# A change to a kernel

A Trainium2 kernel in raw Bass for eight cores. Each change is traced through the code before it is run; then its result is given, and at the end why.

## The inputs

The reference program's inputs, by name, type and shape, before any split over the cores:

~~~text
L0_attn_x: float32 [1, 2048, 128]
L0_attn_theta_log: float32 [64]
L0_attn_nu_log: float32 [64]
L0_attn_gamma_log: float32 [64]
L0_attn_B_re: float32 [64, 128]
L0_attn_B_im: float32 [64, 128]
L0_attn_C_re: float32 [128, 64]
L0_attn_C_im: float32 [128, 64]
L0_attn_D: float32 [128]
L0_ffn_W_qkv: float32 [128, 384]
L0_ffn_b_qkv: float32 [384]
L0_ffn_W_gate: float32 [128, 8]
L0_ffn_b_gate: float32 [8]
L0_ffn_W_experts: float32 [8, 128, 128]
L0_ffn_b_experts: float32 [8, 128]
L1_attn_w_qkv: float32 [128, 3072]
L1_attn_w_out: float32 [1024, 128]
L1_ffn_W1: float32 [128, 512]
L1_ffn_b1: float32 [512]
L1_ffn_W2: float32 [512, 128]
L1_ffn_b2: float32 [128]
~~~

## The kernel

This version passes the check below. Parts that the changes do not touch are left out, as marked.

~~~python
from contextlib import ExitStack
import numpy as np
import concourse.bass as bass
import concourse.mybir as mybir
FP32 = mybir.dt.float32
BF16 = mybir.dt.bfloat16
I32 = mybir.dt.int32
ALU = mybir.AluOpType
ACT = mybir.ActivationFunctionType
AX = mybir.AxisListType
NCORES = 8
P = 128
S, D = 2048, 128
HALF = 16
GLOB = 64
OWN = (S - GLOB) // NCORES
WIN = HALF + OWN
NQ = GLOB + WIN
REST = S - WIN
NCOL = S + GLOB
CH = 512
NC = S // CH
# ... lines 23 to 27 left out
NE = 8
H0, HD0 = 16, 8
NP0 = H0 // 2
# ... lines 31 to 35 left out
BLOCKS = 2
BG = GLOB // NCORES // BLOCKS
BQ = OWN // BLOCKS
# ... lines 39 to 41 left out
GQ = GLOB + HALF
assert BG + BQ == P
TILES = [slice(0, P)] + [slice(GQ + BQ * b - BG, GQ + BQ * (b + 1)) for b in range(BLOCKS)]
QT = len(TILES)
NQP = QT * P
NEG = -1.0e30
BIG = 3.0e38
# ... lines 49 to 60 stand in the diff
KPS = 2
SPP = NT // KPS
NSTEP = NP0 * SPP
UNITS = [(kc, t) for kc in range(NC) for t in range(5)]
NU = len(UNITS)
# ... lines 66 to 78 stand in the diff
    EXTRA.setdefault(_s, []).append(_job)
def lay_out_jobs():
    groups = []
    for p in range(1, NP0):
        for kc in range(NC):
# ... lines 84 to 90 stand in the diff
        jobs.append(("scan", 0, n))
        if n == TURN_LAG:
            jobs.append(("turn_left", 0, 0))
    def next_group():
# ... lines 95 to 117 stand in the diff
JOBS, PRE, BESIDE = lay_out_jobs()
FIRST_SCAN = [job[0] for job in JOBS].index("scan")
LAST_SCAN = max(j for j, job in enumerate(JOBS) if job[0] == "scan")
SCALAR_KINDS = ("u",)
# ... lines 122 to 125 left out
def drains(j):
    return sum(drained_by(i) == drained_by(j) for i in range(j + 1))
# ... lines 128 to 130 left out
def job_index(kind, p, at=0):
    return JOBS.index((kind, p, at))
def build(nc):
    def dram(name, shape, dt=FP32, kind="ExternalInput"):
        return nc.dram_tensor(name, shape, dt, kind=kind).ap()
# ... lines 136 to 147 left out
    be_in = dram("be_in", [NE, D])
    wqkv1_in = dram("wqkv1_in", [D, 3 * H1 * HD1])
    wout_in = dram("wout_in", [H1 * HD1, D])
    W1_in = dram("W1_in", [D, NI * P])
    b1_in = dram("b1_in", [P, NI])
    W2_in = dram("W2_in", [NI * P, D])
    b2_in = dram("b2_in", [D])
# ... lines 155 to 161 stand in the diff
            return ctx.enter_context(nc.sbuf_tensor(name, shape, dt))
        def sem(name):
            return ctx.enter_context(nc.semaphore(name))
        x_res = sb("x_res", [P, QT, D])
        ident = sb("ident", [P, P])
        xqT = sb("xqT", [P, NQ])
        gate_sb = sb("gate_sb", [P, QT, D])
# ... lines 169 to 189 left out
        kop = cut(NP0 * S // 2).bitcast(BF16).rearrange("p (a n) -> p a n", a=NP0)
# ... lines 191 to 205 left out
        xT = sb("xT", [P, NCOL])
        partsK = sb("partsK", [P, 3, S], BF16)
        partsQ = sb("partsQ", [P, 3, NQ], BF16)
        qleft = sb("qleft", [P, 3, H0, NLEFT], BF16)
        blocks = sb("blocks", [P, H0], BF16)
        qop = sb("qop", [P, NP0, NQ], BF16)
        qneg = sb("qneg", [P, LEFT], BF16)
        NPROBS, NPT = 4, 3
# ... lines 214 to 221 stand in the diff
        w_in = sb("w_in", [P, NCOL])
        state = w_in
        NSLOT = 5
        p1 = rot_x[:, 0:NSLOT * 2 * KW].rearrange("p (s g n) -> p s g n", s=NSLOT, g=2)
        st_cos = sb("st_cos", [P, NQ])
        st_sin = sb("st_sin", [P, NQ])
        outT0 = sb("outT0", [P, 2, NQ])
# ... lines 229 to 232 left out
        prm = sb("prm", [P, 3])
# ... lines 234 to 244 left out
        wg_sb = sb("wg_sb", [P, NE])
        bg_all = sb("bg_all", [P, NE])
        we_sb = sb("we_sb", [P, NE, D])
        be_sb = sb("be_sb", [NE + 1, D])
        logits = sb("logits", [P, QT, NE])
        gmax = sb("gmax", [P, QT])
        gsum = sb("gsum", [P, QT])
        gates = sb("gates", [P, QT, NE])
# ... lines 253 to 255 left out
        combT = sb("combT", [NE + 1, NQP])
# ... lines 257 to 264 left out
        left_rows = sb("left_rows", [2, P], BF16)
# ... lines 266 to 269 left out
        ps = ctx.enter_context(nc.psum_tensor("ps", [P, 8, CH], FP32))
# ... lines 271 to 273 left out
        def ring(j):
            return ps[:, ring_bank(j), :]
        SCAN_BANKS = 3
        def scan_bank(n):
            return ps[:, n % SCAN_BANKS, :]
        consts_made = sem("consts_made")
        ident_made = sem("ident_made")
        av_zeroed = sem("av_zeroed")
        vst_ones = sem("vst_ones")
        rows_zeroed = sem("rows_zeroed")
# ... lines 284 to 289 stand in the diff
        x_loaded = [sem(f"x_loaded{g}") for g in range(NC)]
        xres_loaded = sem("xres_loaded")
        prm_loaded = sem("prm_loaded")
        w0_loaded = sem("w0_loaded")
        gw_loaded = sem("gw_loaded")
# ... lines 295 to 307 left out
        filled = sem("filled")
        act_drained = sem("act_drained")
        dve_drained = sem("dve_drained")
        xq_made = sem("xq_made")
        hi_done = sem("hi_done")
        mid_done = sem("mid_done")
        lo_done = sem("lo_done")
        qleft_made = sem("qleft_made")
        q_stored = sem("q_stored")
        q_loaded = sem("q_loaded")
        ones_loaded = sem("ones_loaded")
        k_loaded = [sem(f"k_loaded{p}") for p in range(NP0)]
        k_half_loaded = sem("k_half_loaded")
        left_loaded = sem("left_loaded")
        gate_steps = sem("gate_steps")
        gate_max = sem("gate_max")
        gexp_in = sem("gexp_in")
        gexp_done = sem("gexp_done")
# ... lines 326 to 333 left out
        ring_filled = sem("ring_filled")
        ring_drained = sem("ring_drained")
        scan_filled = sem("scan_filled")
        scan_copied = sem("scan_copied")
# ... lines 338 to 344 left out
        gate0_steps = sem("gate0_steps")
        stats1_done = sem("stats1_done")
        std1_done = sem("std1_done")
        rstd1_done = sem("rstd1_done")
# ... lines 349 to 359 stand in the diff
            nth[kind, c] = (n, seen[eng], b)
        drained = {"act": act_drained, "dve": dve_drained}
        def bank(kind, c):
            return ps[:, nth[kind, c][2], :]
        def before(n):
            same = [m for m in range(n) if pre[m][2] == pre[n][2]]
            return pre[same[-1]] if same else None
        XG = [list(range(0, 5))] + [list(range(4 * g + 1, 4 * g + 5)) for g in range(1, NC)]
        LEVELS = S.bit_length() - 1
        EARLY = (NP0 - 1) * 2 * HD0
# ... lines 370 to 380 stand in the diff
        def part_of(m, a):
            return partsQ[:, a, :] if m == 0 else partsK[:, 2 - a, CH * (m - 1):CH * m]
        def flat(a):
            return a[:, :, :].rearrange("p t d -> p (t d)")
        def layer0_sync(sp):
            for g in range(NC):
                sp.dma_start(x_sb[:, 4 * g + 1:4 * g + 5, :],
                             x_in[CH * g:CH * (g + 1), :].rearrange("(t p) d -> p t d", p=P))\
                  .then_inc(x_loaded[g], 16)
                if g == 0:
# ... lines 391 to 425 stand in the diff
            sp.wait_ge(filled, nth["xT", NC - 1][0] + 1)
            sp.dma_start(decay, keep_in.rearrange("(a n) -> a n", a=1).broadcast_to([P, NCOL])).then_inc(keep_loaded, 16)
            sp.dma_start(we_sb[:, :, :], we_in.rearrange("e d f -> d e f")).then_inc(moe_loaded, 16)
            sp.dma_start(be_sb[0:NE, :], be_in).then_inc(moe_loaded, 16)
            sp.dma_start(be_sb[NE:NE + 1, :], bv_in).then_inc(moe_loaded, 16)
            sp.dma_start(x_res[0:GLOB, 0, :], x_in[S:NCOL, :]).then_inc(xres_loaded, 16)
            for t, tokens in enumerate(TILES):
                first = max(tokens.start, GLOB)
# ... lines 434 to 439 left out
            sp.dma_start(b2_all[:, :], b2_in.rearrange("(a n) -> a n", a=1).broadcast_to([P, D])).then_inc(l1_loaded, 16)
# ... lines 441 to 445 left out
        def layer0_gpsimd(pool):
            pool.memset(ones[:, :], 1.0).then_inc(consts_made, 1)
# ... lines 448 to 454 left out
            pool.affine_select(out=lower[:, :, :], in_=lower[:, :, :], compare_op=ALU.is_gt, fill=0.0,
                               base=0, pattern=[[1, NE], [-1, NE]], channel_multiplier=0).then_inc(consts_made, 1)
            pool.affine_select(out=blocks[:, :], in_=blocks[:, :], compare_op=ALU.is_ge, fill=0.0,
                               base=0, pattern=[[-HD0, H0]], channel_multiplier=1).then_inc(consts_made, 1)
# ... lines 459 to 539 left out
        def layer0_scalar(act):
# ... lines 541 to 563 left out
            def high(m):
                kind, c, n = ("q", 0, NQ) if m == 0 else ("k", m - 1, CH)
                act.wait_ge(filled, nth[kind, c][0] + 1)
                act.activation(part_of(m, 0), bank(kind, c)[:, 0:n], ACT.Identity,
                               bias=bqk_col[:, min(m, 1):min(m, 1) + 1]).then_inc(hi_done, 1)
            def middle(m):
                n = NQ if m == 0 else CH
                act.wait_ge(dve_drained, nth["q", 0][1] if m == 0 else nth["k", m - 1][1])
                act.activation(part_of(m, 1), rest[:, m % 3, 0:n], ACT.Copy).then_inc(mid_done, 1)
# ... lines 573 to 584 left out
            def drain_u(j):
                c = JOBS[j][1]
                n = GLOB if c < 0 else CH
                act.wait_ge(ring_filled, j + 1)
                act.activation(rot_x[:, cols_of(c)], ring(j)[:, 0:n], ACT.Identity, scale=eprm[:, 2:3])\
                   .then_inc(ring_copied, 1)
            def copy_rows(j):
                p = JOBS[j][1]
                act.wait_ge(ring_filled, j + 1)
                act.activation(qop[64:64 + SHIFT, p, 0:LEFT], ring(j)[64:64 + SHIFT, 0:LEFT], ACT.Copy)\
                   .then_inc(rows_copied, 1)
            def drain_v(c):
                drain("v", c, vst[:, TPC * c:TPC * (c + 1), :, 0:HD0],
                      bank("v", c).rearrange("p (t h d) -> p t h d", h=H0, d=HD0))
# ... lines 599 to 613 stand in the diff
                if n >= SCAN_RING:
                    act.wait_ge(ring_drained, drains(scans[n - SCAN_RING]))
# ... lines 616 to 626 stand in the diff
                if p >= 2:
                    act.wait_ge(ring_filled, job_index("out", p - 2) + 1)
                act.activation(outT0[:, p % 2, 0:NQ], av_ps, ACT.Copy).then_inc(out_drained, 1)
            for s in range(NSTEP):
                if 0 <= s - DECAY_AT < NC + 1:
                    act.wait_ge(keep_loaded, 16)
                    cols = cols_of(s - DECAY_AT if s - DECAY_AT < NC else -1)
                    act.activation(decay[:, cols], decay[:, cols], ACT.Identity, scale=r_col[:, 0:1]).then_inc(decay_done, 1)
                p, kk = s // SPP, s % SPP
                if kk == 1 and p > 0:
                    drain_out(p - 1)
                for e in (2 * s, 2 * s + 1):
                    act.wait_ge(scores_ready, e + 1)
# ... lines 640 to 652 stand in the diff
            act.wait_ge(z_sum, 3)
            act.activation(ez[:, :, EARLY:D], attn_sb[:, :, EARLY:D], ACT.Exp, scale=-1.0).then_inc(z_exp, 1)
            act.wait_ge(stats1_done, 2 * QT + 1)
            act.activation(std[:, 0:QT], var_eps[:, 0:QT], ACT.Sqrt).then_inc(std1_done, 1)
        def layer0_tensor(pe):
            def fill_pre(n):
                kind, c, b, eng = pre[n]
                prev = before(n)
                if prev:
                    pe.wait_ge(drained[prev[3]], nth[prev[0], prev[1]][1])
# ... lines 663 to 670 left out
                elif kind == "q":
                    pe.wait_ge(w0_loaded, 2 * 16)
                    pe.wait_ge(act_drained, nth["xT", 0][1])
                    pe.matmul(to[:, 0:GLOB], w0_sb[:, 0, :], xT[:, S:NCOL], start=True, stop=True)
                    mm = pe.matmul(to[:, GLOB:NQ], w0_sb[:, 0, :], xT[:, 0:WIN], start=True, stop=True)
                elif kind == "k":
                    pe.wait_ge(act_drained, nth["xT", c][1])
                    mm = pe.matmul(to, w0_sb[:, 1, :], xT[:, cols_of(c)], start=True, stop=True)
                elif kind == "logits":
                    pe.wait_ge(gw_loaded, 2 * 16)
                    pe.wait_ge(xq_made, 2)
# ... lines 682 to 684 left out
                elif kind == "v":
                    for t in range(TPC):
                        mm = pe.matmul(to[:, P * t:P * (t + 1)], xT[:, CH * c + P * t:CH * c + P * (t + 1)],
                                       w0_sb[:, 2, :], start=True, stop=True)
                else:
                    assert False
                mm.then_inc(filled, 1)
            def max_scores(to, p, kc, t, queries=None, start=True, stop=True):
                keys = slice(CH * kc, CH * (kc + 1))
# ... lines 694 to 704 stand in the diff
                last = same_bank_before(j)
                if last is None:
                    return
                if drained_by(last) == "act":
                    pe.wait_ge(ring_copied, drains(last))
                else:
# ... lines 711 to 719 stand in the diff
                    if at < 2:
                        pe.wait_ge(dve_drained, nth["k", 2 * at][1])
                    if at == 0:
                        pe.wait_ge(qleft_made, 3)
                    pe.wait_ge(lo_done, at + 2)
                    for r in range(NPROD):
# ... lines 726 to 750 stand in the diff
                    pe.wait_ge(ident_made, 1)
                    for a in range(3):
                        cols = slice(A0 + P * a, A0 + P * (a + 1)) if a < 2 else slice(0, GLOB)
                        for first in (True, False):
                            for g in range(2):
                                rows, t = (slice(0, P), 2 * a + g) if a < 2 else (slice(GLOB * g, GLOB * (g + 1)), 4)
                                left = neg_max[rows, p, t:t + 1].broadcast_to([rows.stop - rows.start, SHIFT]) if first \
# ... lines 758 to 760 left out
                elif kind == "turn_left":
                    pe.wait_ge(joined, 2)
                    pe.wait_ge(ident_made, 1)
                    pe.matmul(ring(j)[0:2, 0:P], neg_left[:, 0:1].broadcast_to([P, 2]), ident[:, :], start=True, stop=False)
                    mm = pe.matmul(ring(j)[0:2, 0:P], left_hi[:, :], ident_bf[:, :], start=False, stop=True)
                elif kind == "out":
                    pe.wait_ge(out_drained, p + 1)
                    for t in range(QT):
                        mm = pe.matmul(ring(j)[:, GLOB * t:GLOB * (t + 1)], outT0[:, p % 2, TILES[t]], fold[:, :],
                                       start=True, stop=True)
                elif kind == "u":
# ... lines 772 to 777 stand in the diff
                        mm = pe.transpose(ring(j)[0:NE, P * t:P * (t + 1)], gates[:, t, :], ident[:, :])
                elif kind == "bias":
                    pe.wait_ge(moe_loaded, 3 * 16)
                    pe.wait_ge(ring_drained, drains(job_index("combT", 0)))
                    for t in range(QT):
                        mm = pe.matmul(ring(j)[:, P * t:P * (t + 1)], combT[:, P * t:P * (t + 1)], be_sb[:, :],
# ... lines 784 to 794 left out
                mm.then_inc(ring_filled, 1)
            def scores_T(e):
                s, i = e // 2, e % 2
                p, kt = s // SPP, KPS * (s % SPP) + i
                if kt == 0:
                    pe.wait_ge(ring_drained, drains(job_index("turn", p)))
                    pe.wait_ge(rows_copied, p + 1)
# ... lines 802 to 808 stand in the diff
            def values(s):
                p, kk = s // SPP, s % SPP
                pe.wait_ge(probs_ready, 2 * s + 2)
# ... lines 812 to 816 left out
                        mm = pe.matmul(av_ps[32 * j:32 * j + SUM, :], vst[:, KPS * kk + i, 2 * p + g, :],
                                       probs[:, (2 * s + i) % NPROBS, g, :], start=(kk == 0), stop=(kk == SPP - 1))
                mm.then_inc(probs_used, 1)
# ... lines 820 to 826 stand in the diff
                fill_pre(n)
            for n, j in enumerate(lefts):
                fill_ring(j)
                if n < len(beside_left):
                    fill_pre(beside_left[n])
            for j in range(len(lefts), PRE):
                fill_ring(j)
# ... lines 834 to 841 stand in the diff
            pe.wait_ge(av_zeroed, 1)
            for s in range(NSTEP):
                beside = list(BESIDE[s])
                last = [j for j in beside if JOBS[j][0] == "turn"]
                beside = [j for j in beside if j not in last]
                first = sum(JOBS[j][0] != "max" for j in beside)
                if first < len(beside):
# ... lines 849 to 862 left out
        def layer0_vector(dve):
# ... lines 864 to 876 left out
            def normalise(g):
# ... lines 878 to 882 left out
                for t in tiles[:-1]:
                    dve.tensor_scalar(xn_sb[:, t, :], x_sb[:, t, :], mv[:, t, 0:1], rstd[:, t:t + 1],
                                      ALU.subtract, ALU.mult).then_inc(xn_done, 1)
            def reduce_theta():
                dve.wait_ge(prm_done, 2)
                th = eprm[:, 0:1]
                dve.tensor_scalar(ang_i[:, :], th, 1.0 / (TWO_PI_HI + TWO_PI_LO), None, ALU.mult).then_inc(angle_steps, 1)
# ... lines 890 to 892 left out
                dve.scalar_tensor_tensor(out=ang[:, 1:2], in0=ang[:, 0:1], scalar=-TWO_PI_HI, in1=th,
                                         op0=ALU.mult, op1=ALU.add).then_inc(angle_steps, 1)
                dve.wait_ge(angle_steps, 3)
                dve.scalar_tensor_tensor(out=ang[:, 6:7], in0=ang[:, 0:1], scalar=-TWO_PI_LO, in1=ang[:, 1:2],
                                         op0=ALU.mult, op1=ALU.add).then_inc(angle_steps, 1)
            def halve_angle():
                dve.wait_ge(angle_steps, 4)
                dve.tensor_scalar(ang[:, 2:3], ang[:, 6:7], 0.5, None, ALU.mult).then_inc(angle_steps, 1)
                dve.wait_ge(angle_steps, 5)
                dve.scalar_tensor_tensor(out=ang[:, 7:8], in0=ang[:, 2:3], scalar=-1.0, in1=ang[:, 2:3],
                                         op0=ALU.mult, op1=ALU.max).then_inc(angle_steps, 1)
                dve.wait_ge(angle_steps, 6)
                dve.tensor_scalar(ang[:, 3:4], ang[:, 7:8], -1.0, PI_2, ALU.mult, ALU.add).then_inc(angle_steps, 1)
                dve.tensor_scalar(ang[HID:P, 2:3], ang[HID:P, 2:3], -1.0, None, ALU.mult).then_inc(angle_steps, 1)
            def remainder(m):
                kind, c, n = ("q", 0, NQ) if m == 0 else ("k", m - 1, CH)
                dve.wait_ge(hi_done, m + 1)
                if m >= 3:
                    dve.wait_ge(lo_done, m - 2)
                dve.scalar_tensor_tensor(out=rest[:, m % 3, 0:n], in0=bank(kind, c)[:, 0:n],
                                         scalar=bqk_col[:, min(m, 1):min(m, 1) + 1], in1=part_of(m, 0),
                                         op0=ALU.add, op1=ALU.subtract).then_inc(dve_drained, 1)
# ... lines 915 to 922 stand in the diff
            moments(1)
            normalise(0)
            moments(2)
# ... lines 926 to 932 left out
            dve.wait_ge(lo_done, 1)
            for a in range(3):
                dve.tensor_tensor(qleft[:, a, :, :], partsQ[:, a, LEFT:NQ].unsqueeze(1).broadcast_to([P, H0, NLEFT]),
                                  blocks[:, :].unsqueeze(2).broadcast_to([P, H0, NLEFT]), ALU.mult).then_inc(qleft_made, 1)
# ... lines 937 to 951 stand in the diff
                dve.wait_ge(ring_filled, j + 1)
                dve.tensor_reduce(to, ring(j), AX.X, ALU.max).then_inc(ring_drained, 1)
            drain_max(0)
# ... lines 955 to 960 left out
            def choose_experts():
                dve.wait_ge(gexp_done, 1)
                gstep(dve.tensor_reduce(gsum[:, :], gates[:, :, :], AX.X, ALU.add))
                gstep(dve.reciprocal(gmax[:, :], gsum[:, :]))
                gstep(dve.tensor_tensor(gates[:, :, :], gates[:, :, :], gmax[:, :].unsqueeze(2).broadcast_to([P, QT, NE]),
                                        ALU.mult))
                mine = gates[:, :, :].unsqueeze(3).broadcast_to([P, QT, NE, NE])
                other = gates[:, :, :].unsqueeze(2).broadcast_to([P, QT, NE, NE])
                gstep(dve.tensor_tensor(beats[:, :, :, :], other, mine, ALU.is_gt))
                gstep(dve.tensor_tensor(ties[:, :, :, :], other, mine, ALU.is_equal))
                dve.wait_ge(consts_made, 6)
                gstep(dve.tensor_tensor(ties[:, :, :, :].rearrange("p t e j -> p t (e j)"),
                                        ties[:, :, :, :].rearrange("p t e j -> p t (e j)"),
                                        lower[:, :, :].rearrange("p e j -> p (e j)").unsqueeze(1).broadcast_to([P, QT, NE * NE]),
                                        ALU.mult))
                gstep(dve.tensor_tensor(beats[:, :, :, :], beats[:, :, :, :], ties[:, :, :, :], ALU.add))
                gstep(dve.tensor_reduce(logits[:, :, :], beats[:, :, :, :], AX.X, ALU.add))
                dve.scalar_tensor_tensor(out=gates[:, :, :], in0=logits[:, :, :], scalar=2.0, in1=gates[:, :, :],
                                         op0=ALU.is_lt, op1=ALU.mult).then_inc(comb_done, 1)
            def join_left():
                dve.wait_ge(hi_zeroed, 2)
                dve.tensor_reduce(neg_left[:, 0:1], left_max[:, :], AX.X, ALU.max, negate=True).then_inc(joined, 1)
                dve.tensor_reduce(left_hi[:, 1:2], left_max[:, :], AX.X, ALU.max).then_inc(joined, 1)
            def join(p):
                found = scan_max[:, :] if p == 0 else tile_max[:, p, :]
                found = found.rearrange("p (k t) -> p t k", t=5)
                dve.tensor_reduce(neg_max[:, p, :], found, AX.X, ALU.max, negate=True).then_inc(joined, 1)
                dve.tensor_reduce(max_hi[:, p, :, 1], found, AX.X, ALU.max).then_inc(joined, 1)
            def z_part(cols, n):
                z = attn_sb[:, :, cols]
                dve.tensor_tensor(z, z, gate_sb[:, :, cols], ALU.add).then_inc(z_sum, 1)
                dve.wait_ge(z_sum, 2 * n + 1)
                dve.tensor_tensor(y_sb[:, :, cols], y_sb[:, :, cols], z, ALU.mult).then_inc(z_sum, 1)
            def x1_part(cols, n):
# ... lines 995 to 997 left out
                dve.tensor_scalar(e, e, 1.0, None, ALU.add).then_inc(gate0_steps, 1)
# ... lines 999 to 1001 left out
                dve.tensor_tensor(e, e, y_sb[:, :, cols], ALU.mult).then_inc(gate0_steps, 1)
                dve.wait_ge(gate0_steps, 4 * n + 3)
                dve.tensor_tensor(x_res[:, :, cols], x_res[:, :, cols], e, ALU.add).then_inc(gate0_steps, 1)
            def scan():
                dve.wait_ge(decay_done, NC + 1)
                dve.wait_ge(rot_done, 3 * len(SEGS))
                for n, (cols, phases) in enumerate(SEGS):
                    if n == 1:
                        dve.wait_ge(scan_done, 1)
# ... lines 1011 to 1029 stand in the diff
                    if kind == "max" and UNITS[at] == (NC - 1, 3):
                        dve.wait_ge(ring_drained, drains(j))
                        join(p)
                        if p == NP0 - 1:
                            scan()
                elif kind == "scan":
                    dve.wait_ge(scan_copied, at + 1)
                    dve.tensor_tensor_reduce(
                        scan_out[:, at % SCAN_RING, :], ring(j), scan_in[:, at % SCAN_RING, :], 1.0, -BIG,
                        ALU.add, ALU.max, scan_max[:, at:at + 1]).then_inc(ring_drained, 1)
                    if at == NSCAN - 1:
                        dve.wait_ge(ring_drained, drains(j))
                        join(0)
# ... lines 1043 to 1050 stand in the diff
                    dve.wait_ge(consts_made, 9)
                    dve.tensor_copy(combT[0:NE, :], ring(j)[0:NE, 0:NQP]).then_inc(ring_drained, 1)
                elif kind == "bias":
                    dve.tensor_copy(flat(gate_sb), ring(j)[:, 0:NQP]).then_inc(ring_drained, 1)
                    dve.wait_ge(ring_drained, drains(j))
                elif kind == "moe":
# ... lines 1057 to 1065 left out
                    dve.sem_inc(ring_drained, 1)
                elif kind == "y":
                    dve.tensor_copy(y_sb[:, p, :], ring(j)[:, 0:D]).then_inc(ring_drained, 1)
                    dve.wait_ge(ring_drained, drains(j))
                else:
                    if p == NP0 - 1:
                        dve.wait_ge(sum_steps, NE * QT)
# ... lines 1073 to 1075 left out
                    dve.wait_ge(ring_filled, j + 1)
                    sums = ring(j)[:, 0:QT * GLOB].rearrange("p (t g d) -> p t g d", g=2, d=32)
                    rden = rden0[:, :].rearrange("p (t g) -> p t g", g=2)
                    dve.reciprocal(rden, sums[:, :, :, HD0]).then_inc(out_rden, 1)
# ... lines 1080 to 1135 left out
        for n, (kind, c, eng) in enumerate(pre1):
# ... lines 1137 to 1172 left out
        def layer1_tensor(pe):
            def fill1(n):
# ... lines 1175 to 1200 left out
                elif kind == "v":
                    part, half = c // 2, c % 2
# ... lines 1203 to 1215 left out
            def scores(n):
# ... lines 1217 to 1222 left out
                for to, frm in (((0, KW), 0),) if b == 0 else ((((0, GLOB), 0), ((GLOB, KW), NQ - KB))):
                    for g in range(2):
                        rows = slice(HD1 * g, HD1 * (g + 1))
# ... lines 1226 to 1228 left out
            def turn(n):
# ... lines 1230 to 1397 left out
        with nc.Block() as block:
            @block.sync
            def _(sp):
# ... lines 1401 to 1403 left out
            def _(pool):
# ... lines 1405 to 1407 left out
            def _(act):
# ... lines 1409 to 1411 left out
            def _(pe):
# ... lines 1413 to 1415 left out
            def _(dve):
# ... lines 1417 to 1429 left out
        blocks.append(np.concatenate([globals_, np.concatenate([np.zeros((BQ, GLOB)), window], axis=1)]))
# ... lines 1431 to 1470 left out
    for core in range(NCORES):
# ... lines 1472 to 1479 left out
~~~

## The check

Each version is built for the chip and then run in the instruction-level simulator with its race detector on. The run must end, and the outputs must be finite and agree with the reference within bounds. A version can fail by a data race, a semaphore race, a deadlock, NaN or inf, wrong values, a read of memory that it has not written, or a refusal by the build. The simulator fills memory that was never written with NaN and refuses most reads of bytes that still belong to an earlier tile.

## Change 1, to the kernel above

~~~diff
--- before.py
+++ after.py
@@ -49,12 +49,13 @@
 TWO_PI_HI = 6.28125
 TWO_PI_LO = 0.0019353071795864769
 PI_2 = 1.5707963267948966
-Q_PART = [0, 0, 1, 1, 0, 2]
-K_PART = [2, 1, 1, 0, 0, 0]
+Q_PART = [0, 0, 1, 0, 1, 2]
+K_PART = [0, 1, 0, 2, 1, 0]
 NPROD = len(Q_PART)
-KR = NPROD * HD0
 SHIFT = 2
-KX = SHIFT + KR
+STRIDE = SHIFT + NPROD
+HALF_ROWS = STRIDE * HD0
+assert HALF_ROWS == 64
 A0, A1, LEFT = GLOB, GLOB + P, GLOB + 2 * P
 NLEFT = NQ - LEFT
 assert NLEFT * H0 == P
@@ -66,13 +67,14 @@
 SCANS = [(half, t) for half in range(NC // 2) for t in range(5)]
 NSCAN = len(SCANS)
 SCAN_RING = 4
-TURN_LAG = 2
+TURN_LAG = 3
 GROUPS_PER_KC = 3
 BEFORE_TURN, LEAD = 1, 2
-GAIN = 1
+GAIN = 2
+TURN_AFTER = 2
 EXTRA = {SPP * (p + 1) + 2: [("out", p, 0)] for p in range(NP0 - 1)}
 for _s, _job in [(2, ("u", -1, 0)), (3, ("u", 0, 0)), (4, ("u", 1, 0)), (5, ("u", 2, 0)), (6, ("u", 3, 0)),
-                 (44, ("combT", 0, 0)), (46, ("bias", 0, 0)),
+                 (40, ("logits", 0, 0)), (49, ("combT", 0, 0)), (51, ("bias", 0, 0)),
                  (NSTEP - 9, ("moe", 0, 0)), (NSTEP - 8, ("moe", 0, 1)), (NSTEP - 7, ("moe", 1, 0)), (NSTEP - 5, ("moe", 1, 1)),
                  (NSTEP - 4, ("moe", 2, 0)), (NSTEP - 4, ("moe", 2, 1)),
                  (NSTEP - 3, ("y", 0, 0)), (NSTEP - 2, ("y", 1, 0)), (NSTEP - 1, ("y", 2, 0))]:
@@ -84,7 +86,7 @@
             duo0, duo1, both = ([("max", p, 5 * kc + t) for t in ts] for ts in ((0, 1), (2, 3), (4,)))
             groups += [duo0, both, duo1]
     per_pair = GROUPS_PER_KC * NC
-    at, jobs, turns = 0, [], []
+    at, jobs = 0, []
     for kc in range(NC):
         jobs.append(("left", 0, kc))
     for n in range(NSCAN):
@@ -95,23 +97,23 @@
         nonlocal at
         jobs.extend(groups[at])
         at += 1
-        if turns:
-            jobs.append(("turn", turns.pop(0), 0))
-        if at % per_pair == 0:
-            turns.append(at // per_pair)
+        if at % per_pair == TURN_AFTER and at > per_pair:
+            jobs.append(("turn", at // per_pair, 0))
     for n in range(LEAD):
         if n == BEFORE_TURN:
             jobs.append(("turn", 0, 0))
         next_group()
-    pre, beside = len(jobs), []
+    pre, beside, last_group = len(jobs), [], 0
     for s in range(NSTEP):
         begin = len(jobs)
         jobs.extend(EXTRA.get(s, []))
         goal = LEAD + per_pair * (s + 1) // SPP + min(GAIN, s // 2)
         while at < min(goal, len(groups)):
             next_group()
-        if at == len(groups) and turns:
-            jobs.append(("turn", turns.pop(0), 0))
+        if at == len(groups) and ("turn", NP0 - 1, 0) not in jobs and s > last_group:
+            jobs.append(("turn", NP0 - 1, 0))
+        if at < len(groups):
+            last_group = s + 1
         beside.append(range(begin, len(jobs)))
     jobs.append(("out", NP0 - 1, 0))
     return jobs, pre, beside
@@ -155,7 +157,7 @@
     mask_in = dram("mask_in", [BLOCKS, P, KW])
     pick_in = dram("pick_in", [P, BLOCKS * BG])
     out = dram("out", [BLOCKS, P, D], kind="ExternalOutput")
-    q_heads = dram("q_heads", [H0, KR, NQ], BF16, kind="Internal")
+    q_heads = dram("q_heads", [3, 2 * HD0, NP0, NQ], BF16, kind="Internal")
     ctx = ExitStack()
     with ctx:
         def sb(name, shape, dt=FP32):
@@ -214,8 +216,9 @@
         probs = sb("probs", [P, NPROBS, 2, NQ])
         rest = probs[:, :, :, :].rearrange("p s g n -> p s (g n)")[:, :, 0:CH]
         scan_in = rest[:, 0:SCAN_RING, :]
-        ones = sb("ones", [SHIFT, CH], BF16)
+        ones = sb("ones", [2 * HD0, CH], BF16)
         ident_bf = sb("ident_bf", [P, P], BF16)
+        warm_col = sb("warm_col", [P, 1])
         cos_t = sb("cos_t", [P, S])
         sin_t = sb("sin_t", [P, S])
         rot_x = sb("rot_x", [P, NCOL])
@@ -284,6 +287,9 @@
         qop_zeroed = sem("qop_zeroed")
         hi_zeroed = sem("hi_zeroed")
         qneg_made = sem("qneg_made")
+        q0_loaded = sem("q0_loaded")
+        warmed = sem("warmed")
+        exp_warm = sem("exp_warm")
         joined = sem("joined")
         rows_copied = sem("rows_copied")
         ring_copied = sem("ring_copied")
@@ -349,11 +355,11 @@
         xn1_done = sem("xn1_done")
         pre = [("xT", -1, 0, "act"), ("xT", 0, 1, "act"), ("q", 0, 4, "dve"), ("xT", 1, 2, "act"),
                ("k", 0, 5, "dve"), ("xT", 2, 3, "act"), ("k", 1, 6, "dve"), ("xT", 3, 0, "act"), ("k", 2, 7, "dve"),
-               ("k", 3, 4, "dve"), ("logits", 0, 1, "dve"), ("v", 0, 2, "act"), ("v", 1, 3, "act")]
+               ("k", 3, 4, "dve"), ("v", 0, 3, "act")]
         FIRST_BESIDE = len(pre)
-        kinds = [("v", 2, 4), ("v", 3, 3)]
+        kinds = [("v", 1, 3), ("v", 2, 3), ("v", 3, 3)]
         pre += [(k, c, b, "act") for k, c, b in kinds]
-        beside_scan = {2 * n + 1: FIRST_BESIDE + n for n in range(len(kinds))}
+        beside_scan = {3 * n + 1: FIRST_BESIDE + n for n in range(len(kinds))}
         nth, seen = {}, {"act": 0, "dve": 0}
         for n, (kind, c, b, eng) in enumerate(pre):
             seen[eng] += 1
@@ -370,11 +376,16 @@
         def cols_of(c):
             return slice(S, NCOL) if c < 0 else slice(CH * c, CH * (c + 1))
         SEGS = [(slice(WIN, S), slice(0, REST)), (slice(0, WIN), slice(REST, S)), (slice(S, NCOL), slice(0, GLOB))]
-        RUN = 2 * HD0
-        assert K_PART == [2, 1, 1, 0, 0, 0]
+        PAIR = 2 * HD0
+        def rows_of(n):
+            return slice(n, n + STRIDE * (PAIR - 1) + 1, STRIDE)
         NEAR = 6
-        DECAY_AT = 30
-        BUSY = [24, 10, 12, 49]
+        DECAY_AT = 32
+        GEXP_AT = 42
+        GATES_AT = 44
+        LEFT_AT = 6
+        BUSY = [24, 0, 12, 49]
+        WARM = 2
         def keep_busy(pe, n, b):
             for _ in range(n):
                 pe.transpose(ps[:, b, 0:P], ident[:, :], ident[:, :])
@@ -391,35 +402,33 @@
                     sp.wait_ge(rows_zeroed, 1)
                     sp.dma_start(x_sb[0:GLOB, 0, :], x_in[S:NCOL, :]).then_inc(x_loaded[0], 16)
             sp.wait_ge(consts_made, 1)
-            for g in range(2):
-                sp.dma_start(kop[64 * g:64 * g + SHIFT, :, :].rearrange("p a (r n) -> p (a r) n", n=CH),
-                             ones[:, :].unsqueeze(1).broadcast_to([SHIFT, NP0 * NC, CH])).then_inc(ones_loaded, 16)
+            for n in range(SHIFT):
+                sp.dma_start(kop[rows_of(n), :, :].rearrange("p a (r n) -> p (a r) n", n=CH),
+                             ones[:, :].unsqueeze(1).broadcast_to([PAIR, NP0 * NC, CH])).then_inc(ones_loaded, 16)
+            sp.wait_ge(qop_zeroed, 1)
             for part, ready in ((0, hi_done), (1, mid_done), (2, lo_done)):
                 sp.wait_ge(ready, 1)
                 for r in range(NPROD):
                     if Q_PART[r] == part:
-                        rows = q_heads[:, RUN * (r // 2):RUN * (r // 2 + 1), :].rearrange("h (d i) n -> i h d n", i=2)
-                        sp.dma_start(rows[r % 2], partsQ[:, part, :]).then_inc(q_stored, 16)
-            def load_k(p, cols, loaded):
-                for g in range(2):
-                    heads, row = slice(HD0 * (2 * p + g), HD0 * (2 * p + g + 1)), 64 * g + SHIFT
-                    for slot in range(2):
-                        sp.dma_start(kop[row + RUN * slot:row + RUN * (slot + 1), p, cols],
-                                     partsK[heads, slot:slot + 2, cols]).then_inc(loaded, 16)
-                    sp.dma_start(kop[row + 2 * RUN:row + KR, p, cols],
-                                 partsK[heads, 2, cols].unsqueeze(1).broadcast_to([HD0, 2, cols.stop - cols.start]))\
-                      .then_inc(loaded, 16)
-            sp.wait_ge(lo_done, 1 + NC // 2)
-            load_k(0, slice(0, S // 2), k_loaded[0])
-            sp.wait_ge(lo_done, 1 + NC)
-            load_k(0, slice(S // 2, S), k_half_loaded)
+                        sp.dma_start(qop[rows_of(SHIFT + r), 0, :], partsQ[0:PAIR, part, :]).then_inc(q0_loaded, 16)
+            def load_k(p, cols, part, loaded):
+                for r in range(NPROD):
+                    if K_PART[r] == part:
+                        sp.dma_start(kop[rows_of(SHIFT + r), p, cols], partsK[PAIR * p:PAIR * (p + 1), 2 - part, cols])\
+                          .then_inc(loaded, 16)
+            for half, loaded in ((0, k_loaded[0]), (1, k_half_loaded)):
+                for part, ready in ((0, hi_done), (1, mid_done), (2, lo_done)):
+                    sp.wait_ge(ready, 1 + NC // 2 * (half + 1))
+                    load_k(0, slice(S // 2 * half, S // 2 * (half + 1)), part, loaded)
             for p in range(1, 3):
-                load_k(p, slice(0, S), k_loaded[p])
+                for part in range(3):
+                    load_k(p, slice(0, S), part, k_loaded[p])
             sp.dma_start(BT[:, :], BT_in).then_inc(rec_loaded, 16)
             sp.dma_start(CT[:, :, :], CT_in.rearrange("a k m -> k a m")).then_inc(rec_loaded, 16)
             sp.dma_start(D_col[:, :], D_in).then_inc(rec_loaded, 16)
             for p in range(3, NP0):
-                load_k(p, slice(0, S), k_loaded[p])
+                for part in range(3):
+                    load_k(p, slice(0, S), part, k_loaded[p])
             sp.wait_ge(ring_copied, drains(job_index("u", NC - 1)))
             for g in range(2):
                 sp.dma_start(w_in[HID * g:HID * (g + 1), :], rot_x[HID * (1 - g):HID * (2 - g), :]).then_inc(swapped, 16)
@@ -599,15 +608,11 @@
             high(NC)
             middle(NC - 1)
             middle(NC)
-            act.wait_ge(q_stored, NPROD * 16)
-            for g in range(2):
-                act.dma_start(qop[64 * g + SHIFT:64 * g + KX, :, :], q_heads.rearrange("(p g) r n -> g r p n", g=2)[g])\
-                   .then_inc(q_loaded, 16)
-            act.wait_ge(gexp_in, 1)
-            act.activation(gates[:, :, :], logits[:, :, :], ACT.Exp).then_inc(gexp_done, 1)
+            for part in range(3):
+                act.wait_ge(lo_done, 1)
+                act.dma_start(q_heads[part].rearrange("e p n -> p e n"), partsQ[:, part, :]).then_inc(q_stored, 16)
             act.wait_ge(vst_ones, 1)
             drain_v(0)
-            drain_v(1)
             scans = [j for j, job in enumerate(JOBS) if job[0] == "scan"]
             for n in range(NSCAN):
                 act.wait_ge(scan_filled, n + 1)
@@ -616,11 +621,17 @@
                 act.activation(scan_in[:, n % SCAN_RING, :], scan_bank(n), ACT.Relu).then_inc(scan_copied, 1)
                 if n in beside_scan:
                     drain_v(pre[beside_scan[n]][1])
-            act.wait_ge(ring_drained, drains(job_index("turn_left", 0)))
-            for g in range(2):
-                act.dma_start(qop[64 * g:64 * g + SHIFT, :, LEFT:NQ],
-                              left_rows[:, :].rearrange("a (b g n) -> a b g n", g=2, n=NLEFT)[:, :, g, :])\
-                   .then_inc(left_loaded, 16)
+                if n == 0:
+                    act.wait_ge(q_stored, 3 * 16)
+                if n < NPROD:
+                    act.dma_start(qop[rows_of(SHIFT + n), 1:NP0, :], q_heads[Q_PART[n], :, 1:NP0, :]).then_inc(q_loaded, 16)
+                if n == LEFT_AT:
+                    act.wait_ge(ring_drained, drains(job_index("turn_left", 0)))
+                    for g in range(2):
+                        act.dma_start(qop[64 * g:64 * g + SHIFT, :, LEFT:NQ],
+                                      left_rows[:, :].rearrange("a (b g n) -> a b g n", g=2, n=NLEFT)[:, :, g, :])\
+                           .then_inc(left_loaded, 16)
+            act.activation(warm_col[:, :], prm[:, 0:1], ACT.Exp).then_inc(exp_warm, 1)
             copy_rows(job_index("turn", 0))
             def drain_out(p):
                 act.wait_ge(probs_used, SPP * (p + 1))
@@ -640,13 +651,12 @@
                     if s >= 2:
                         act.wait_ge(probs_used, s - 1)
                     act.activation(probs[:, e % NPROBS, :, :], exp_ps[e % 2], ACT.Exp, scale=SC0).then_inc(probs_ready, 1)
-                    if e % 2 == 0:
-                        for j in BESIDE[s - 1] if s > 0 else ():
-                            if JOBS[j][0] == "turn":
-                                copy_rows(j)
-                        for j in BESIDE[s]:
-                            if JOBS[j][0] == "u":
-                                drain_u(j)
+                    for j in BESIDE[s]:
+                        if JOBS[j][0] == ("u", "turn")[e % 2]:
+                            (drain_u, copy_rows)[e % 2](j)
+                if s == GEXP_AT:
+                    act.wait_ge(gexp_in, 1)
+                    act.activation(gates[:, :, :], logits[:, :, :], ACT.Exp).then_inc(gexp_done, 1)
             drain_out(NP0 - 1)
             act.wait_ge(z_sum, 1)
             act.activation(ez[:, :, 0:EARLY], attn_sb[:, :, 0:EARLY], ACT.Exp, scale=-1.0).then_inc(z_exp, 1)
@@ -694,11 +704,11 @@
                 queries = qop[:, p, :] if queries is None else queries
                 if t == 4:
                     for g in range(2):
-                        rows = slice(64 * g, 64 * g + KX)
+                        rows = slice(64 * g, 64 * (g + 1))
                         mm = pe.matmul(to[GLOB * g:GLOB * (g + 1), :], queries[rows, 0:GLOB], kop[rows, p, keys],
                                        start=start, stop=stop)
                 else:
-                    first, rows = (A0, A1)[t // 2], slice(64 * (t % 2), 64 * (t % 2) + KX)
+                    first, rows = (A0, A1)[t // 2], slice(64 * (t % 2), 64 * (t % 2 + 1))
                     mm = pe.matmul(to, queries[rows, first:first + P], kop[rows, p, keys], start=start, stop=stop)
                 return mm
             def ring_free(j):
@@ -711,9 +721,14 @@
                     pe.wait_ge(ring_drained, drains(last))
                 if JOBS[last][0] == "turn":
                     pe.wait_ge(rows_copied, JOBS[last][1] + 1)
+            def keep_warm(n):
+                for _ in range(n):
+                    mm = pe.matmul(ps[:, 4, :], ident_bf[:, :], partsK[:, 2, 0:CH], start=True, stop=True)
+                return mm
             def fill_ring(j):
                 kind, p, at = JOBS[j]
-                ring_free(j)
+                if kind != "scan":
+                    ring_free(j)
                 if j + 1 < len(JOBS) and kind == "max" and UNITS[at][1] in (0, 2):
                     ring_free(j + 1)
                 if kind == "left":
@@ -726,25 +741,35 @@
                         mm = pe.matmul(ring(j), qleft[:, Q_PART[r], :, :].rearrange("p h n -> p (h n)"),
                                        partsK[:, 2 - K_PART[r], CH * at:CH * (at + 1)], start=(r == 0), stop=(r == NPROD - 1))
                 elif kind == "scan":
+                    half, t = SCANS[at]
+                    if t in (1, 3):
+                        return
+                    both = (at, at + 1) if t < 4 else (at,)
                     if at == 0:
-                        pe.wait_ge(k_loaded[p], 16 * 2 * 3)
-                        pe.wait_ge(q_loaded, 2 * 16)
+                        pe.wait_ge(k_loaded[p], 16 * NPROD)
+                        pe.wait_ge(q0_loaded, NPROD * 16)
                         pe.wait_ge(ones_loaded, 2 * 16)
-                        pe.wait_ge(qop_zeroed, 2)
-                        pe.wait_ge(qneg_made, 2)
-                        pe.wait_ge(act_drained, nth["v", 0][1])
-                        pe.wait_ge(dve_drained, nth["logits", 0][1])
+                        pe.wait_ge(qneg_made, 1)
+                        pe.wait_ge(ident_made, 1)
+                        pe.wait_ge(act_drained, nth["xT", NC - 1][1])
                     if at == NSCAN // 2:
-                        pe.wait_ge(k_half_loaded, 16 * 2 * 3)
-                    half, t = SCANS[at]
-                    if at >= SCAN_BANKS:
-                        pe.wait_ge(scan_copied, at - SCAN_BANKS + 1)
-                    mm = max_scores(ring(j), p, 2 * half, t)
-                    max_scores(scan_bank(at), p, 2 * half + 1, t, stop=False)
-                    max_scores(scan_bank(at), p, 2 * half, t, qneg[:, :], start=False).then_inc(scan_filled, 1)
+                        pe.wait_ge(k_half_loaded, 16 * NPROD)
+                    for n in both:
+                        ring_free(j + n - at)
+                        if n >= SCAN_BANKS:
+                            pe.wait_ge(scan_copied, n - SCAN_BANKS + 1)
+                    for n in both:
+                        max_scores(ring(j + n - at), p, 2 * half, t + n - at).then_inc(ring_filled, 1)
+                    for n in both:
+                        max_scores(scan_bank(n), p, 2 * half + 1, t + n - at, stop=False)
+                    for n in both:
+                        max_scores(scan_bank(n), p, 2 * half, t + n - at, qneg[:, :], start=False).then_inc(scan_filled, 1)
+                    keep_warm(WARM)
+                    return
                 elif kind == "max":
                     if at == 0:
-                        pe.wait_ge(k_loaded[p], 16 * 2 * 3)
+                        pe.wait_ge(k_loaded[p], 16 * NPROD)
+                        pe.wait_ge(q_loaded, NPROD * 16)
                     mm = max_scores(ring(j), p, *UNITS[at])
                 elif kind == "turn":
                     pe.wait_ge(joined, 2 * (p + 2))
@@ -772,6 +797,11 @@
                     if p < 0:
                         pe.wait_ge(rec_loaded, 3 * 16)
                     mm = pe.matmul(ring(j)[:, 0:GLOB if p < 0 else CH], BT[:, :], xT[:, cols_of(p)], start=True, stop=True)
+                elif kind == "logits":
+                    pe.wait_ge(gw_loaded, 2 * 16)
+                    pe.wait_ge(xq_made, 2)
+                    for t in range(QT):
+                        mm = pe.matmul(ring(j)[:, NE * t:NE * (t + 1)], xqT[:, TILES[t]], wg_sb[:, :], start=True, stop=True)
                 elif kind == "combT":
                     pe.wait_ge(comb_done, 1)
                     for t in range(QT):
@@ -802,7 +832,7 @@
                 if e >= 2:
                     pe.wait_ge(probs_ready, e - 1)
                 for g in range(2):
-                    rows = slice(64 * g, 64 * g + KX)
+                    rows = slice(64 * g, 64 * (g + 1))
                     mm = pe.matmul(exp_ps[e % 2][:, g, :], kop[rows, p, P * kt:P * (kt + 1)], qop[rows, p, :],
                                    start=True, stop=True)
                 mm.then_inc(scores_ready, 1)
@@ -820,7 +850,7 @@
             pe.wait_ge(consts_made, 5)
             keep_busy(pe, BUSY[0], 7)
             lefts = [j for j in range(PRE) if JOBS[j][0] == "left"]
-            beside_left = range(FIRST_BESIDE - 3, FIRST_BESIDE)
+            beside_left = range(FIRST_BESIDE - 1, FIRST_BESIDE)
             for n in range(beside_left.start):
                 if pre[n][0] == "q":
                     keep_busy(pe, BUSY[1], 7)
@@ -834,8 +864,7 @@
                 if JOBS[j][0] == "scan" and JOBS[j][2] in beside_scan:
                     fill_pre(beside_scan[JOBS[j][2]])
                 if j == LAST_SCAN:
-                    pe.wait_ge(scan_copied, NSCAN - 2)
-                    keep_busy(pe, BUSY[2], (NSCAN - 3) % SCAN_BANKS)
+                    keep_warm(BUSY[2]).then_inc(warmed, 1)
             pe.wait_ge(act_drained, seen["act"])
             pe.wait_ge(scan_copied, NSCAN)
             pe.wait_ge(left_loaded, 2 * 16)
@@ -915,8 +944,7 @@
             dve.memset(x_sb[GLOB:P, 0, :], 0.0).then_inc(rows_zeroed, 1)
             dve.memset(max_hi[:, :, :, :], 0.0).then_inc(hi_zeroed, 1)
             dve.memset(left_hi[:, :], 0.0).then_inc(hi_zeroed, 1)
-            for g in range(2):
-                dve.memset(qop[64 * g:64 * g + SHIFT, :, 0:LEFT], 0.0).then_inc(qop_zeroed, 1)
+            dve.memset(qop[:, :, :], 0.0).then_inc(qop_zeroed, 1)
             reduce_theta()
             halve_angle()
             moments(0)
@@ -937,15 +965,9 @@
             remainder(2)
             remainder(3)
             remainder(4)
-            dve.wait_ge(filled, nth["logits", 0][0] + 1)
-            dve.wait_ge(gw_loaded, 2 * 16)
-            dve.tensor_tensor(logits[:, :, :], bank("logits", 0)[:, 0:QT * NE].rearrange("p (t e) -> p t e", e=NE),
-                              bg_all[:, :].unsqueeze(1).broadcast_to([P, QT, NE]), ALU.add).then_inc(dve_drained, 1)
-            dve.wait_ge(dve_drained, nth["logits", 0][1])
-            dve.tensor_reduce(gmax[:, :], logits[:, :, :], AX.X, ALU.max).then_inc(gate_max, 1)
-            dve.wait_ge(gate_max, 1)
-            dve.tensor_tensor(logits[:, :, :], logits[:, :, :], gmax[:, :].unsqueeze(2).broadcast_to([P, QT, NE]),
-                              ALU.subtract).then_inc(gexp_in, 1)
+            dve.wait_ge(qop_zeroed, 1)
+            dve.wait_ge(q0_loaded, NPROD * 16)
+            dve.tensor_scalar(qneg[:, :], qop[:, 0, 0:LEFT], -1.0, None, ALU.mult).then_inc(qneg_made, 1)
             def drain_max(j):
                 kind, p, at = JOBS[j]
                 to = left_max[:, at:at + 1] if kind == "left" else tile_max[:, p, at:at + 1]
@@ -1011,19 +1033,14 @@
                     dve.tensor_tensor_scan(state[:, cols], decay[:, cols], rot_x[:, cols],
                                            state[:, S - 1:S] if n == 1 else 0.0, ALU.mult, ALU.add).then_inc(scan_done, 1)
             for j, (kind, p, at) in enumerate(JOBS):
+                if j == BESIDE[GATES_AT][0]:
+                    choose_experts()
                 if j == 0 or drained_by(j) == "act":
                     continue
-                if kind in ("scan", "turn", "turn_left", "y", "combT", "bias", "moe"):
+                if kind in ("scan", "turn", "turn_left", "y", "logits", "combT", "bias", "moe"):
                     dve.wait_ge(ring_filled, j + 1)
                 if kind in ("left", "max"):
                     drain_max(j)
-                    if kind == "left" and at == 1:
-                        dve.wait_ge(q_loaded, 2 * 16)
-                        for g in range(2):
-                            rows = slice(64 * g, 64 * g + KX)
-                            dve.wait_ge(qop_zeroed, 2)
-                            dve.tensor_scalar(qneg[rows, :], qop[rows, 0, 0:LEFT], -1.0, None, ALU.mult).then_inc(qneg_made, 1)
-                        choose_experts()
                     if kind == "left" and at == NC - 1:
                         dve.wait_ge(ring_drained, drains(j))
                         join_left()
@@ -1043,8 +1060,17 @@
                 elif kind == "turn":
                     dve.tensor_copy(qop[0:SHIFT, p, 0:LEFT], ring(j)[0:SHIFT, 0:LEFT]).then_inc(ring_drained, 1)
                     if p == 0:
-                        dve.wait_ge(act_drained, seen["act"])
+                        dve.wait_ge(warmed, 1)
                         dve.memset(av_ps, 0.0).then_inc(av_zeroed, 1)
+                elif kind == "logits":
+                    dve.wait_ge(gw_loaded, 2 * 16)
+                    dve.tensor_tensor(logits[:, :, :], ring(j)[:, 0:QT * NE].rearrange("p (t e) -> p t e", e=NE),
+                                      bg_all[:, :].unsqueeze(1).broadcast_to([P, QT, NE]), ALU.add).then_inc(ring_drained, 1)
+                    dve.wait_ge(ring_drained, drains(j))
+                    dve.tensor_reduce(gmax[:, :], logits[:, :, :], AX.X, ALU.max).then_inc(gate_max, 1)
+                    dve.wait_ge(gate_max, 1)
+                    dve.tensor_tensor(logits[:, :, :], logits[:, :, :], gmax[:, :].unsqueeze(2).broadcast_to([P, QT, NE]),
+                                      ALU.subtract).then_inc(gexp_in, 1)
                 elif kind == "turn_left":
                     dve.tensor_copy(left_rows[:, :], ring(j)[0:2, 0:P]).then_inc(ring_drained, 1)
                 elif kind == "combT":
~~~

### Trace

1. The hunks in order.
   - Constants: part order, rows per head dim (STRIDE 8), TURN_LAG 3, GAIN 2, `logits` as a job at step 40, combT at 49, bias at 51.
   - `lay_out_jobs`: turn p goes two groups after its pair, and the last turn after the last group.
   - `q_heads` becomes [3, 16, NP0, NQ]; `ones` gets 16 partitions; `warm_col` and three semaphores are new.
   - `pre` loses logits and puts v0 to v3 in bank 3.
   - Sync: strided row loads, and `q0_loaded` directly into pair 0.
   - Scalar: stores to `q_heads`, then six loads into `qop` within the scans, left rows at n=6, gate exp after step 42, rows copied in the same step.
   - Tensor: 64-row operands, paired scans, `keep_warm` into bank 4.
   - Vector: whole `qop` memset, `qneg`, logits job, `choose_experts` at `BESIDE[44][0]`, and `warmed` before the `av_ps` memset.

2. Row layout. `rows_of(n)` gives n, n+8, ..., n+120, which is 16 rows; n=7 ends at 127. Head g covers rows 64g to 64g+63. Rows with remainder 0 and 1 get ones in `kop`; remainders 2 to 7 get the six K parts. In `qop` the memset fills everything with 0, q fills remainders 2 to 7, and the shift goes to rows 0, 1, 64, 65. Could ones in rows 8, 9, ... add to a score? They meet zeros in `qop`. Every contracted row is written: kop by eight DMAs per pair (two for the ones), qop by the memset. The part pairs are (0,0),(0,1),(1,0),(0,2),(1,1),(2,0), the same six products as before.

3. K loads. Half 0 waits `hi_done`, `mid_done`, `lo_done` ≥ 3, that is q and chunks 0 and 1, columns 0 to 1023. Half 1 waits 5. Each calls `load_k` once per part: 3+2+1 = 6 DMAs, matching `16 * NPROD`. Later pairs also total 6. The waits ask for full totals, so partial DMA increments cannot satisfy them.

4. Query loads. Sync waits `qop_zeroed` 1 before filling `qop[..., 0, :]`. Scalar stores three parts after `lo_done` 1 and waits `q_stored` 48 before reading `q_heads`. Does Scalar's load race with the memset, since Scalar has no `qop_zeroed` wait? The load follows `scan_filled` 1, whose matmuls follow PE's wait on `q0_loaded`, issued after Sync's `qop_zeroed` wait. Ordered. Six loads at n=0..5 give 96 in `q_loaded`, which the first max job awaits. The store puts partition 16p+e at [e, p]; the load reads e as rows, so the indices agree.

5. `qneg`. It is written on all 128 partitions from `qop[:, 0, 0:LEFT]`, after `qop_zeroed` 1 and `q0_loaded` 96. PE waits `qneg_made` 1, the only increment. The left DMA touches columns from LEFT on, and turn 0 writes only after its fill, behind the scans.

6. Paired scans. Jobs: lefts 0-3, scans 0-3 at j=4-7, turn_left 8, scan 4 at 9, then scans 5-9 at 10-14. Pairs are (0,1),(2,3),(5,6),(7,8), each adjacent in j; with TURN_LAG 3 turn_left falls outside a pair. Each job increments `ring_filled` once and `scan_filled` once, and the return skips the common increment. Waits on `scan_copied`: n=3 needs 1, n=6 needs 4, n=8 needs 6, n=9 needs 7; all earlier copies are already filled. Pair members write different banks from different row tiles, so the Trainium skill's PSUM rule about row tiles in one bank is not touched.

7. Is there a cycle at Scalar n=6? It waits for turn_left's drain (j=8). PE filled j=8 before scans 5 and 6, and Vector needs only `scan_copied` ≤ 4 to get there. No cycle. Beside the scans, v1 at 1, v2 at 4, v3 at 7 each wait for the previous v drained at n=–, 1, 4 (v0 before the scans). Those drains precede in Scalar's order.

8. Banks 0 to 4. Scan 0 waits `act_drained` for xT 3, the last user of banks 0 to 2. Is bank 4 free when `keep_warm` writes it? k 3 sits there; left 3 waits `lo_done` 5, which needs middle(4), which waits k 3's `dve_drained`. `ident_made` 1 covers `ident_bf`, as `turn_left` relies on it with the same count. Bank 4 is then cleared by `dve.memset(av_ps, 0.0)` behind `warmed`, incremented by the last of the 12 matmuls. The Trainium skill on TensorE has matmuls complete in program order, so the single increment suffices. The definition of `av_ps` is left out.

9. Schedule. NSTEP is 64, per_pair 12, 84 groups. The goal is 2+12(s+1)//8+2 from s=4. s=5 gives 13 and s=6 gives 14, so turn 1 is in step 6 and is needed at 8. s=14 gives 26 (turn 2), s=46 gives 74 (turn 6). In each the previous goal is one less, so the turn is the final job, matching PE issuing turns last and `ring_filled` counting in j order. The end: s=52 gives 83, `last_group` 53; s=53 reaches 84; the turn for pair 7 lands in 54 and is needed at 56.

10. Is `BESIDE[44]` empty, so that `[0]` would raise? Goals at 43 and 44 are 70 and 71, so one group lies there.

11. Gate chain. Logits fill in step 40; Vector makes `gexp_in`; Scalar runs exp after step 42; Vector waits `gexp_done` before step 44's first job. Step 42's exps need scores 84 and 85, whose jobs come before that point. combT in step 49 waits `comb_done`. Where `beats` and `ties` live is left out.

12. `copy_rows` in the same step: it follows exp 2s+1, so `values(s)` has its `probs_ready` 2s+2 and score 2s+3 its bound too. PE can reach the turn; its exact slot in the step is left out. Function and kind are both indexed by e%2, so they match. The logits bank is drained by Vector since SCALAR_KINDS holds only u.

13. `warm_col` reads `prm`, whose load wait by Scalar is in left-out lines; Vector's `prm_done` chain reaches Scalar through later drains. Growth is a few bytes.

14. Weighing: no fault is certain. The riskiest new access is the `keep_warm` write in bank 4, closed by left 3's `lo_done` wait and by `dve.wait_ge(warmed, 1)`. Remaining doubt lies with strided-partition DMA and hidden aliases. The forecast is a pass.

Verdict before the run: it passes the check (chance of passing: 82 in 100).

### Result

The version passed the check. It also gave the right result on a Trainium2 chip.

## Why change 1 passed

A near version failed with a data race:

~~~text
PsumBankConflict: PSUM bank conflict (core 0): DVE READ(ps) and the earlier PE WRITE(ps) both use PSUM bank 5, partitions 0-31, and nothing orders them: the earlier instruction is PE instruction #97 and engine DVE is only synchronized with PE instructions through #92.
Prior Instruction I-1231 :  PE Matmult out=[dt.float32@ps_set+2560:[[4096, 2], [1, 128]]] in=[dt.bfloat16@ident_bf_set:[[128, 128], [1, 128]], dt.bfloat16@left_hi_set:[[2, 128], [1, 2]]] start_tensor_calc=False stop_tensor_calc=True tile_size=(128, 32) tile_position=(0, 0)  update:S[ring_filled]++1
[cut]
~~~

From that version to this one:

~~~diff
--- before.py
+++ after.py
@@ -68,5 +68,5 @@
 NSCAN = len(SCANS)
 SCAN_RING = 4
-TURN_LAG = 2
+TURN_LAG = 3
 GROUPS_PER_KC = 3
 BEFORE_TURN, LEAD = 1, 2
@@ -770,4 +770,5 @@
                     if at == 0:
                         pe.wait_ge(k_loaded[p], 16 * NPROD)
+                        pe.wait_ge(q_loaded, NPROD * 16)
                     mm = max_scores(ring(j), p, *UNITS[at])
                 elif kind == "turn":
~~~

The change could most easily have broken in the paired scans. At `t` 0 or 2, `fill_ring` fills jobs `j` and `j + 1` and returns early for the second, so both scans must stand side by side in `JOBS`.

With `TURN_LAG = 3` the order is lefts 0-3, scans 0-3 at 4-7, `turn_left` at 8 and scan 4 at 9. The pairs (0,1), (2,3), (5,6) and (7,8) all stay whole.

In the near version `TURN_LAG = 2` put `turn_left` at 7, between scan 2 (6) and scan 3 (8). The pair's second matmul wrote `ring(7)` and raised `ring_filled` to 8. That is exactly the `j + 1` Vector awaits before copying `turn_left`. The later matmul on `left_hi` was thus unordered with that read. The message names this write, at offset 2560 = 5 × 512, bank 5; the reader is likely the `left_rows` copy.

The rule comes from the code (counts follow job order) and the message. The PSUM page adds that two engines in one bank × quadrant collide.

The other differing line, `pe.wait_ge(q_loaded, NPROD * 16)`, orders the loads of `qop` pairs 1 to 7 before the first max job. The message does not concern it, and its absence alone was not run.

The trace in hindsight. Step 6 decided it: `turn_left` "falls outside a pair". Step 4 found the `q_loaded` wait.

Step 2 is false in "eight DMAs per pair (two for the ones)": six K loads per pair (twelve for pair 0, six in each half), plus two ones loads covering all pairs together. Step 8 is loose in "the last user of banks 0 to 2": xT 3 is the latest of their users but uses bank 0 only; the cumulative `act_drained` count covers the others.

Steps 8 (`ident_bf`, `av_ps`), 11 (`beats`, `ties`), 12 (the turn's slot) and 13 (`prm`) rested on left-out lines; step 13's chain is a guess. Step 14 ranks bank 4 as riskiest, while the near run broke at the pairing. The pass settles the strided loads and aliases for the simulator, and the chip result was right.

To carry over. When one loop turn fills two queued jobs and returns early for the second, check with real indices that no other job can fall between them, since the consumer counts fills in job order.
